# A change to a kernel

A Trainium2 kernel in raw Bass. Each change is traced through the code before it is run; then its result is given, and at the end why.

## The inputs

From the reference program:

~~~python
kernel_name = 'mk_flamingo_gated_d2_seqx_r4_f7d096'
~~~

The reference program's inputs, by name, type and shape:

~~~text
x: float32 [1, 2048, 256]
ctx_2048: float32 [1, 1601, 512]
mask_BxS2_if0: int32 [1, 1601]
mask_BxS2_ik0: int32 [1, 1601]
g_xattn: float32 [2]
g_ffn: float32 [2]
L0_xattn_W_in: float32 [256, 256]
L0_xattn_b_in: float32 [256]
L0_xattn_g_res: float32 [256]
L0_xattn_g_init: float32 [512]
L0_ffn_router_w: float32 [256, 8]
L0_ffn_router_b: float32 [8]
L0_ffn_w1: float32 [8, 256, 2048]
L0_ffn_w2: float32 [8, 1024, 256]
L1_xattn_b: float32 [1]
L1_ffn_rw1: float32 [256, 1024]
L1_ffn_rb1: float32 [1024]
L1_ffn_rw2: float32 [1024, 8]
L1_ffn_rb2: float32 [8]
L1_ffn_w1: float32 [8, 256, 1024]
L1_ffn_b1: float32 [8, 1024]
L1_ffn_w2: float32 [8, 1024, 256]
L1_ffn_b2: float32 [8, 256]
~~~

## The kernel

This version passes the check below. Parts that the changes do not touch are left out, as marked.

~~~python
from contextlib import ExitStack
import numpy as np
import concourse.bass as bass
from concourse import mybir
F32 = mybir.dt.float32
F32R = mybir.dt.float32r
I32 = mybir.dt.int32
U32 = mybir.dt.uint32
BF16 = mybir.dt.bfloat16
ALU = mybir.AluOpType
ACT = mybir.ActivationFunctionType
AX = mybir.AxisListType
P = 128
D = 256
T = 2048
NC = T // P
S2 = 1601
NK = 13
REM = S2 - 12 * P
E = 8
FF = 1024
NT0 = T // P + E - 1
NT1 = 2 * T // P + E - 1
EPS = 1e-5
MASKED = -1e30
BEYOND = -3e38
C_ID, C_L, C_L2, C_U, C_ONE = 0, 128, 256, 384, 512
C_SEG, C_IO8, C_IOT, C_TP, C_SEG16 = 640, 896, 904, 944, 960
C_PAD, C_LAST, C_UI, C_I128 = 1088, 1089, 1090, 1218
C_SEL = 1346
C_N = 1354
SMN = 3048
def constants():
    c = np.zeros((P, C_N), np.float32)
    dt = -np.log(-np.expm1(-0.001))
    a = np.exp(-dt)
    j = np.arange(P)
    gap = (j[None, :] - j[:, None]).astype(np.float64)
    c[:, C_ID:C_ID + P] = np.eye(P)
    c[:, C_L:C_L + P] = np.where(gap >= 0, np.power(a, np.maximum(gap, 0)), 0.0)
    c[:, C_L2:C_L2 + P] = np.power(a, np.minimum(gap + P, 60.0))
    c[:, C_U:C_U + P] = gap > 0
    c[:, C_ONE:C_ONE + P] = 1.0
    seg = np.ones((E, 32), np.float32)
    seg[:, 0] = 0.0
    c[:, C_SEG:C_SEG + E * 32] = seg.reshape(-1)
    c[:, C_SEG16:C_SEG16 + E * 16] = seg[:, :16].reshape(-1)
    c[:, C_IO8:C_IO8 + E] = np.arange(E)
    c[:, C_IOT:C_IOT + 40] = np.arange(40)
    c[:, C_TP:C_TP + NC] = np.arange(NC)[None, :] * P + j[:, None] + 1
    c[REM:, C_PAD] = BEYOND
    c[P - 1, C_LAST] = 1.0
    c[:, C_UI:C_UI + P] = gap >= 0
    c[:, C_I128:C_I128 + P] = j[None, :]
    c[:, C_SEL:C_SEL + E] = j[:, None] % 32 == np.arange(E)[None, :]
    return c
class Chain:
    def __init__(self, sem):
        self.sem, self.n = sem, 0
    def step(self, e, made):
        self.n += 1
        made.then_inc(self.sem, 1)
        e.wait_ge(self.sem, self.n)
def build(nc, cst, x, ctx_2048, plen, kmask, g_xattn, g_ffn, W_in, b_in, g_res, g_init, rw0, rb0, w01, w02,
          att_b, rw1, rb1, rw2, rb2, w11, w12, b12, out):
    es = ExitStack()
    with es:
        def sb(name, shape, dt=F32):
            return es.enter_context(nc.sbuf_tensor(name, shape, dt))[:, :]
        def sem(name):
            return es.enter_context(nc.semaphore(name))
        X = sb("X", [P, NC * D]).rearrange("p (c d) -> p c d", d=D)
        WS = [sb(f"WS{i}", [P, 6144]) for i in range(2)]
        KS = sb("KS", [P, E * NK * P], F32R).rearrange("p (h k) -> p h k", h=E)
        V = sb("V", [P, NK * D]).rearrange("p (c d) -> p c d", d=D)
        Z0 = sb("Z0", [P, 4096])
        Z1 = sb("Z1", [P, 4096])
        QS = [sb(f"QS{i}", [P, 2048], F32R).rearrange("p (h q) -> p h q", h=4) for i in range(2)]
        AK = [sb(f"AK{i}", [P, 1024], F32R).rearrange("p (h c) -> p h c", h=8) for i in range(2)]
        AU = [sb(f"AU{i}", [P, 512], F32R).rearrange("p (h c) -> p h c", h=4) for i in range(2)]
        MBH = sb("MBH", [P, 2 * NK], F32R)
        CT = sb("CT", [P, C_N])
        SM = sb("SM", [P, SMN])
        SI = sb("SI", [P, 168], I32)
        CK = Z1[:, 0:NK * D].rearrange("p (c d) -> p c d", d=D)
        PQ = es.enter_context(nc.psum_tensor("PQ", [P, 2048], F32))[:, :]
        PB = [PQ[:, 512 * i:512 * i + 512] for i in range(4)]
        PB += [es.enter_context(nc.psum_tensor(f"PB{i}", [P, 512], F32))[:, :] for i in range(4, 8)]
        def scratch(name, rows):
            return nc.dram_tensor(name, [rows, D], F32, kind="Internal").ap()
        dep_d, xn0, xn1, yd = (scratch(n, r) for n, r in (
            ("dep_d", NK * P), ("xn0", P + T), ("xn1", P + T), ("yd", P + T)))
        at = [0]
        def sm(n):
            at[0] += n
            assert at[0] <= SMN, at[0]
            return SM[:, at[0] - n:at[0]]
        ident, ones = CT[:, C_ID:C_ID + P], CT[:, C_ONE:C_ONE + P]
        gates, tg, attb, gres = sm(4), sm(4), sm(1), sm(2)
        rw0s, rb0s, rb1s, rb2s = sm(16), sm(8), sm(8), sm(8)
        ssk, ssv, rs, mb = sm(NK), sm(NK), sm(NK), sm(NK)
        st6, mv, rst, rst2, nh = sm(NC * 6), sm(NC * 2), sm(NC), sm(NC), sm(16)
        flag = sm(4)
        lg, la, OH = sm(NC * E), sm(NC * E), sm(2 * NC * E)
        inc, rk = sm(2 * NC * E), sm(2 * NC * E)
        m1, m2, pr, tt, pos = sm(NC), sm(NC), sm(2 * NC), sm(NC), sm(2 * NC)
        nti, bi, bas, far = sm(E), sm(E), sm(E), sm(E)
        tile, lane, tabp, row = sm(2 * NC), sm(2 * NC), sm(40), sm(2 * NC)
        mxx, sc7 = sm(40), sm(280)
        VW = V.rearrange("p c d -> p (c d)")
        plugi, posi, eidi, ntii, mski = SI[:, 0:16], SI[:, 16:48], SI[:, 48:88], SI[:, 88:96], SI[:, 96:109]
        tabi = SI[:, 128:168]
        leni, poi, poh = SI[:, 109:122], SI[:, 56:69], SI[:, 69:82]
        lenf, vv, hi, lo = sm(NK), sm(NK), sm(NK), sm(NK)
        hst, cn, wrp = sm(NC), sm(NC), sm(4)
        hoh = sm(NK * NC).rearrange("p (j c) -> p j c", c=NC)
        LOH = Z0[:, 2304:2304 + NK * P].rearrange("p (j q) -> p j q", q=P)
        iota128 = CT[:, C_I128:C_I128 + P]
        Win = Z0[:, 0:512].rearrange("p (k n) -> p k n", k=2)
        gIB, bIB = Z0[:, 512:768], Z0[:, 768:1024]
        U3 = [Z0[:, 1024 + 256 * i:1280 + 256 * i] for i in range(3)]
        DR = [Z0[:, 1792 + 256 * i:2048 + 256 * i] for i in range(2)]
        zero = Z1[:, 3584:3840]
        HIN = [WS[1][:, 256 * i:256 * i + 256] for i in range(4)]
        HT = [WS[1][:, 1024 + 256 * i:1280 + 256 * i] for i in range(4)]
        DG = [WS[1][:, 2048 + 256 * i:2304 + 256 * i] for i in range(4)]
        XN, XT = HIN, HT
        FXL = [Z0[:, 256 * i:256 * i + 256] for i in range(2)] + [Z1[:, 3328:3584], Z1[:, 3840:4096]]
        FXT = [Z0[:, 512 + 256 * i:768 + 256 * i] for i in range(2)]
        FS = [Z0[:, 1024 + 512 * i:1536 + 512 * i] for i in range(4)]
        FY = [Z0[:, 3072 + 256 * i:3328 + 256 * i] for i in range(2)]
        FB = [Z0[:, 3584 + 256 * i:3840 + 256 * i] for i in range(2)]
        RW1 = Z0[:, 0:2048].rearrange("p (k n) -> p k n", k=2)
        QT = [Z0[:, 2048 + 128 * i:2176 + 128 * i] for i in range(2)]
        REC, OT = Z0[:, 2304:2816], Z0[:, 2816:3328]
        MP = [Z0[:, 3328 + 16 * i:3344 + 16 * i] for i in range(2)]
        MX = Z0[:, 3360:3364]
        RT = Z0[:, 3368:3384]
        GR0 = [WS[1][:, 2048 + 256 * i:2304 + 256 * i] for i in range(NC)]
        PT = [Z1[:, 512 * i:512 * i + 512] for i in range(8)]
        PT += [WS[0][:, 2048 + 512 * i:2560 + 512 * i] for i in range(8)]
        ACC = [WS[i][:, 0:2048] for i in range(2)]
        PIECE = 402
        XR = [WS[1][:, 5120 + 256 * i:5376 + 256 * i] for i in range(4)]
        XG = [WS[1][:, o:o + 1024].rearrange("p (k q) -> p k q", k=2) for o in (2048, 3072, 4096, 0)]
        HR = [Z1[:, 512 * i:512 * i + 512] for i in range(8)]
        RW2 = VW[:, 2560:2816].rearrange("p (f e) -> p f e", e=32)
        LT = Z0[:, 2048:2560]
# ... lines 149 to 167 left out
        v_xn, t_xn, a_xt, t_lg = sem("v_xn"), sem("t_xn"), sem("a_xt"), sem("t_lg")
        v_la, a_ex, v_oh, t_rank, v_slot, t_tab, v_tab, v_eid = (
            [sem(f"{n}{l}") for l in range(2)] for n in ("v_la", "a_ex", "v_oh", "t_rank", "v_slot", "t_tab", "v_tab", "v_eid"))
        v_flag, t_flag, v_mbh, v_ka, t_ka = (sem(n) for n in ("v_flag", "t_flag", "v_mbh", "v_ka", "t_ka"))
        t_tr, a_tr, t_up, t_down, v_y = (
# ... lines 173 to 177 left out
            sem(n) for n in ("t_s", "a_p", "p_acc", "t_v", "a_ot", "a_rec", "t_rec", "v_rt", "t_ot", "v_ot", "v_x3"))
        t_xr, v_xr, v_xg, t_hr, a_hr, t_lm, v_lt, t_lt = (
            sem(n) for n in ("t_xr", "v_xr", "v_xg", "t_hr", "a_hr", "t_lm", "v_lt", "t_lt"))
        vc = Chain(sem("v_own"))
        pc = Chain(sem("p_own"))
        def slot_table(l):
            nt, cc = (NT0, NT1)[l], NC * (1 + l)
            lanes = WS[1][:, 4096 - cc * P:4096].rearrange("p (q n) -> p q n", n=P)
            hot = WS[1][:, 4096:4096 + cc * nt].rearrange("p (q t) -> p q t", t=nt)
            vals = (WS[1][:, 4608:4608 + 2 * cc * nt] if l == 0 else VW[:, 0:2 * cc * nt])
            return lanes, hot, vals.rearrange("p (q s t) -> p q s t", s=2, t=nt)
        bank_of = {}
        def landed(i, slots):
            return 16 * (i // slots + 1)
        def val_done(n, kc, hh):
            before = 80 * n + 4 * kc + 4 * max(0, (kc - 1) // 2)
            return before + hh + (5 if kc and kc % 2 == 0 else 1)
        def acc_done(n, kc, hh):
            return 24 * n + 4 * (max(kc, 1) // 2) + hh + 1
        def on_pool(kc):
            return kc == 0 or kc % 2 == 1
        def interleaved(maxima, scores, values, attended, turned_out, into_x, prepared):
            side = iter(())
# ... lines 201 to 226 left out
        def _(e):
            def turned(ring, key, ins, done):
                b = ring["banks"][ring["n"] % len(ring["banks"])]
                ring["n"] += 1
                bank_of[key] = b
                if ring["free"].get(b):
                    e.wait_ge(*ring["free"][b])
                ring["free"][b] = done
                for i, v in enumerate(ins):
                    t = e.transpose(PB[b][:, i * P:i * P + P], v, ident)
                return t
# ... lines 238 to 290 left out
                        e.wait_ge(v_x1, NC)
                    e.matmul(PB[6][:, b * E:b * E + E], XT[b % 4][:, 0:P], rw0s[:, 0:E], start=True, stop=False)
                    e.matmul(PB[6][:, b * E:b * E + E], XT[b % 4][:, P:2 * P], rw0s[:, E:2 * E], start=False,
                             stop=True).then_inc(t_lg, 1)
            def ranks(l):
                n = E * NC * (1 + l)
                e.wait_ge(v_oh[l], 1)
                e.matmul(PB[4][:, 0:n], CT[:, C_U:C_U + P], OH[:, 0:n], start=True, stop=True)
                e.matmul(PB[5][:, 0:n], ones, OH[:, 0:n], start=True, stop=True).then_inc(t_rank[l], 1)
            def tables(l):
                nt, cc = (NT0, NT1)[l], NC * (1 + l)
                lanes, _, vals = slot_table(l)
                for q in range(cc):
                    if q % 8 == 0:
                        e.wait_ge(v_slot[l], q // 8 + 1)
                    t = e.matmul(PB[6][:, 0:2 * nt], lanes[:, q, :], vals[:, q, :, :].rearrange("p s t -> p (s t)"),
                                 start=q == 0, stop=q == cc - 1)
                t.then_inc(t_tab[l], 1)
            ranks(0)
            tables(0)
            e.wait_ge(v_flag, 1)
            e.matmul(PB[4][0:1, 0:P], flag[:, 0:1], ident, start=True, stop=True).then_inc(t_flag, 1)
            e.wait_ge(v_flag, 2)
            e.matmul(PB[4][:, 0:1], CT[0:1, C_ONE:C_ONE + P], flag[0:1, 1:2], start=True, stop=True).then_inc(t_flag, 1)
            def experts(l, nt, ring, extra):
                up_n = 2 * FF if l == 0 else FF
                def turn_x(i):
                    e.wait_ge(d_xl[l][i % 4], landed(i, 4))
                    turned(ring, ("x", l, i), [FXL[i % 4][:, k * P:k * P + P] for k in range(2)],
                           (a_tr[l], ring["n"] + 1)).then_inc(t_tr[l], 1)
                    bank_of["xt", l, i] = ring["n"]
                def up(c):
# ... lines 323 to 329 left out
                    if l == 1 and c >= 4:
                        e.wait_ge(a_h, c - 3)
                    for part in range(2 - l):
                        bank = PB[2 * (c % 2) + part] if l == 0 else PB[c % 4]
                        for j in range(4):
                            o = part * FF + (4 * n + j) * P
                            for k in range(2):
                                t = e.matmul(bank[:, j * P:j * P + P], w[:, k, o:o + P], FXT[i % 2][:, k * P:k * P + P],
                                             start=k == 0, stop=k == 1)
                        t.then_inc(t_up[l], 1)
                def down(c):
                    i, n = divmod(c, 2)
                    w = WS[i % 2][:, 4096:6144].rearrange("p (c n) -> p c n", c=8)
                    y = PB[6 + i % 2][:, 0:D]
                    e.wait_ge((v_h, a_h)[l], c + 1)
                    if n == 0:
                        e.wait_ge(d_down[l][i % 2], landed(i, 2))
                        if i >= 2:
                            e.wait_ge(v_y[l], i - 1)
                    for j in range(4):
                        t = e.matmul(y, FS[c % 4][:, j * P:j * P + P], w[:, 4 * n + j, :],
                                     start=n == 0 and j == 0, stop=n == 1 and j == 3)
                    t.then_inc(t_down[l], 1)
                turn_x(0)
# ... lines 354 to 362 left out
            def keys(c):
                if c % 2 == 0 and 1 <= c // 2 <= NK:
                    k = c // 2 - 1
                    e.wait_ge(v_ka, k + 1)
                    for f in range(2):
                        t = turned(ring0, ("k", k, f), [AK[k % 2][:, 4 * f + h, :].bitcast(F32) for h in range(4)],
                                   (a_tr[0], ring0["n"] + 1))
                        t.then_inc(t_tr[0], 1)
                        bank_of["kt", k, f] = ring0["n"]
# ... lines 372 to 376 left out
                def turn_q(t4):
                    j = 4 * n + t4
                    e.wait_ge(p_q, j + 1)
                    turned(ring, ("q", j), [AK[j % 2][:, h, :].bitcast(F32) for h in range(4)],
                           (a_q, j + 1)).then_inc(t_q, 1)
                def turn_m(t4):
                    j = 4 * n + t4
                    e.wait_ge(v_m, j + 1)
                    turned(ring, ("m", j), [AU[j % 2][:, h, :].bitcast(F32) for h in range(4)],
                           (a_m, j + 1)).then_inc(t_m, 1)
# ... lines 387 to 408 left out
            def scores(n, kc, hh):
                g = 52 * n + 4 * kc + hh
                if kc == 0 and hh == 0:
                    e.wait_ge(a_m, 4 * n + 4)
                if g >= 3:
                    e.wait_ge(a_p, g - 2)
                e.matmul(PB[g % 3], KS[:, 4 * (n % 2) + hh, kc * P:kc * P + P], QS[n % 2][:, hh, :],
                         start=True, stop=True).then_inc(t_s, 1)
            def summed(n, kc, start, stop, src):
                for hh in range(4):
                    e.matmul(PB[7][32 * hh:32 * hh + 32, :], ones[:, 0:32], src(hh), start=start, stop=stop,
                             tile_position=(0, 32 * hh)).then_inc(t_v, 1)
# ... lines 421 to 437 left out
            def turned_out(n):
                e.wait_ge(a_rec, n + 1)
                for j in range(4):
                    t = e.transpose(PB[7][:, j * P:j * P + P], REC[:, j * P:j * P + P], ident)
                t.then_inc(t_rec, 1)
                e.wait_ge(a_ot, n + 1)
                turned(ring, ("o", n), [OT[:, j * P:j * P + P] for j in range(4)], (v_ot, n + 1)).then_inc(t_ot, 1)
            for _ in maxima(0):
                pass
            def prepared(c):
                e.wait_ge(v_xr, c + 1)
                turned(ring, ("xr", c), [XR[c % 4][:, k * P:k * P + P] for k in range(2)],
                       (v_xg, c + 1)).then_inc(t_xr, 1)
            interleaved(maxima, scores, values, lambda n: None, turned_out, lambda n, part: None, prepared)
            def hidden(m):
                g, f = divmod(m, 8)
                if f == 0:
                    e.wait_ge(v_xg, 4 * g + 4)
                if m == 0:
                    e.wait_ge(d_rw1, 16)
                    e.wait_ge(a_p, 416)
                if m >= 3:
                    e.wait_ge(a_hr, m - 2)
                for k in range(2):
                    t = e.matmul(PB[m % 3], RW1[:, k, f * P:f * P + P], XG[g][:, k, :], start=k == 0, stop=k == 1)
                t.then_inc(t_hr, 1)
            def partial_logits(h):
                g, half = divmod(h, 2)
                e.wait_ge(a_hr, 4 * h + 4)
                if h == 0:
                    e.wait_ge(d_rw2, 16)
                    e.wait_ge(a_ot, 8)
                if half == 0 and g:
                    e.wait_ge(v_lt, g)
                for j in range(4):
                    t = e.matmul(PB[6][32 * j:32 * j + 32, :], RW2[:, 4 * half + j, :], HR[(4 * h + j) % 8],
                                 start=half == 0, stop=half == 1, tile_position=(0, 32 * j))
                t.then_inc(t_lm, 1)
            def logits_of(g):
                e.wait_ge(v_lt, g + 1)
                if g == 0:
                    e.wait_ge(v_rt, 8)
                for t4 in range(4):
                    c = 4 * g + t4
                    t = e.matmul(PB[7][:, c * E:c * E + E], LT[:, t4 * P:t4 * P + P], CT[:, C_SEL:C_SEL + E], start=True,
                                 stop=True)
                t.then_inc(t_lt, 1)
# ... lines 485 to 500 left out
        def _(e):
            def stats(c):
                vc.step(e, e.bn_stats(st6[:, 6 * c:6 * c + 6], X[:, c, :]))
                e.bn_aggr(mv[:, 2 * c:2 * c + 2], st6[:, 6 * c:6 * c + 6]).then_inc(vc.sem, 1)
                vc.n += 1
            def inv_std(a=0, b=NC):
                e.wait_ge(vc.sem, vc.n)
                e.tensor_scalar(rst[:, a:b], var[:, a:b], EPS, None, ALU.add).then_inc(v_pw, 1)
# ... lines 509 to 527 left out
            e.tensor_tensor(LOH, lo.unsqueeze(2).broadcast_to([P, NK, P]),
                            iota128.unsqueeze(1).broadcast_to([P, NK, P]), ALU.is_equal).then_inc(v_loh, 1)
            e.wait_ge(t_plg, 2)
            e.tensor_copy(hst, PB[3][:, 0:NC]).then_inc(v_hst, 1)
# ... lines 532 to 543 left out
            vc.step(e, e.tensor_scalar(tt, tt, 0.0, None, ALU.max))
            e.tensor_copy(plugi, tt).then_inc(v_plug, 1)
            e.wait_ge(d_ctx, 80)
            e.wait_ge(a_ss, 2 * NK)
# ... lines 548 to 551 left out
            def evac_dep(c):
                e.wait_ge(t_dep, c + 1)
                if c >= 2:
                    e.wait_ge(d_dep[c % 2], landed(c - 2, 2))
                e.tensor_tensor(DR[c % 2], PB[6 + c % 2][:, 0:D], bIB, ALU.add).then_inc(v_dep, 1)
# ... lines 557 to 593 left out
            def route(l, rb, nt, logits):
                picks = 1 + l
                cc = NC * picks
                n = E * cc
                l3, a3 = (v.rearrange("p (c e) -> p c e", e=E) for v in (lg, la))
                iota = CT[:, C_IO8:C_IO8 + E].unsqueeze(1).broadcast_to([P, NC, E])
                oh = OH[:, 0:n].rearrange("p (e c) -> p c e", e=E)
                def pick(k, m, done=None):
                    vc.step(e, e.tensor_reduce(m, l3, AX.X, ALU.max))
                    vc.step(e, e.tensor_tensor(a3, l3, m.unsqueeze(2).broadcast_to([P, NC, E]), ALU.is_lt))
                    vc.step(e, e.scalar_tensor_tensor(a3, a3, 100.0, iota, ALU.mult, ALU.add))
                    vc.step(e, e.tensor_reduce(tt, a3, AX.X, ALU.min))
                    vc.step(e, e.tensor_tensor(oh[:, k * NC:(k + 1) * NC, :], iota,
                                               tt.unsqueeze(2).broadcast_to([P, NC, E]), ALU.is_equal))
                vc.step(e, e.tensor_tensor(l3, logits, rb.unsqueeze(1).broadcast_to([P, NC, E]), ALU.add))
                pick(0, m1)
                if picks == 1:
                    e.tensor_tensor(a3, l3, m1.unsqueeze(2).broadcast_to([P, NC, E]), ALU.subtract).then_inc(v_la[l], 1)
                    e.wait_ge(a_ex[l], 1)
                    vc.step(e, e.tensor_reduce(pr[:, 0:NC], a3, AX.X, ALU.add))
                    vc.step(e, e.reciprocal(pr[:, 0:NC], pr[:, 0:NC]))
                else:
                    vc.step(e, e.scalar_tensor_tensor(l3, oh[:, 0:NC, :], -3.0e38, l3, ALU.mult, ALU.add))
                    pick(1, m2)
                    e.tensor_tensor(tt, m2, m1, ALU.subtract).then_inc(v_la[l], 1)
                    e.wait_ge(a_ex[l], 1)
                    vc.step(e, e.tensor_scalar(m1, tt, 1.0, None, ALU.add))
                    vc.step(e, e.reciprocal(pr[:, 0:NC], m1))
                    vc.step(e, e.tensor_tensor(pr[:, NC:2 * NC], pr[:, 0:NC], tt, ALU.mult))
                e.tensor_scalar(pr[:, 0:cc], pr[:, 0:cc], tg[:, 2 + l:3 + l], None, ALU.mult).then_inc(v_oh[l], 1)
                e.wait_ge(t_rank[l], 1)
                seg = CT[:, C_SEG:C_SEG + n] if picks == 2 else CT[:, C_SEG16:C_SEG16 + n]
                vc.step(e, e.tensor_tensor_scan(inc[:, 0:n], seg, PB[5][:, 0:n], 0.0, ALU.mult, ALU.add))
                vc.step(e, e.tensor_tensor(rk[:, 0:n], inc[:, 0:n], PB[5][:, 0:n], ALU.subtract))
                vc.step(e, e.tensor_tensor(rk[:, 0:n], rk[:, 0:n], PB[4][:, 0:n], ALU.add))
                last = inc[:, 0:n].rearrange("p (e c) -> p e c", e=E)[:, :, cc - 1]
                vc.step(e, e.tensor_scalar(ntii, last, float(P - 1), None, ALU.add))
                vc.step(e, e.tensor_single_scalar(ntii, ntii, 7, ALU.arith_shift_right))
                vc.step(e, e.tensor_scalar(nti, ntii, 1.0, -1.0, ALU.max, ALU.add))
                vc.step(e, e.tensor_tensor_scan(bi, ones[:, 0:E], nti, 0.0, ALU.mult, ALU.add))
                vc.step(e, e.tensor_tensor(bas, bi, nti, ALU.subtract))
                vc.step(e, e.tensor_scalar(bas, bas, float(P), float(7 * P), ALU.mult, ALU.add))
                vc.step(e, e.scalar_tensor_tensor(far, CT[:, C_IO8:C_IO8 + E], float(P), bas, ALU.mult, ALU.subtract))
                r3 = rk[:, 0:n].rearrange("p (e c) -> p e c", e=E)
                i3 = inc[:, 0:n].rearrange("p (e c) -> p e c", e=E)
                vc.step(e, e.scalar_tensor_tensor(i3, r3, float(P), far.unsqueeze(2).broadcast_to([P, E, cc]), ALU.is_lt,
                                                  ALU.mult))
                vc.step(e, e.tensor_tensor(r3, r3, bas.unsqueeze(2).broadcast_to([P, E, cc]), ALU.add))
                vc.step(e, e.tensor_tensor(rk[:, 0:n], rk[:, 0:n], inc[:, 0:n], ALU.add))
                vc.step(e, e.tensor_tensor(rk[:, 0:n], rk[:, 0:n], OH[:, 0:n], ALU.mult))
                vc.step(e, e.tensor_reduce(pos[:, 0:cc], rk[:, 0:n].rearrange("p (e c) -> p c e", e=E), AX.X, ALU.add))
                vc.step(e, e.tensor_copy(posi[:, 0:cc], pos[:, 0:cc]))
                vc.step(e, e.tensor_single_scalar(posi[:, 0:cc], posi[:, 0:cc], 7, ALU.arith_shift_right))
                vc.step(e, e.tensor_copy(tile[:, 0:cc], posi[:, 0:cc]))
                vc.step(e, e.scalar_tensor_tensor(lane[:, 0:cc], tile[:, 0:cc], -float(P), pos[:, 0:cc], ALU.mult, ALU.add))
                lanes, hot, vals = slot_table(l)
                if l == 1:
                    for i in range(4):
                        e.wait_ge(d_xn[1][i], landed(NC - 1, 4))
                vc.step(e, e.tensor_tensor(hot, CT[:, C_IOT:C_IOT + nt].unsqueeze(1).broadcast_to([P, cc, nt]),
                                           tile[:, 0:cc].unsqueeze(2).broadcast_to([P, cc, nt]), ALU.is_equal))
                for k in range(picks):
                    vc.step(e, e.tensor_tensor(row[:, k * NC:(k + 1) * NC], CT[:, C_TP:C_TP + NC],
                                               lane[:, k * NC:(k + 1) * NC], ALU.subtract))
                e.scalar_tensor_tensor(vals[:, :, 0, :], row[:, 0:cc].unsqueeze(2).broadcast_to([P, cc, nt]),
                                       float(P - 1), hot, ALU.add, ALU.mult)
                e.tensor_tensor(vals[:, :, 1, :], hot, pr[:, 0:cc].unsqueeze(2).broadcast_to([P, cc, nt]), ALU.mult)
                for q in range(0, cc, 8):
                    e.tensor_tensor(lanes[:, q:q + 8, :], iota128.unsqueeze(1).broadcast_to([P, 8, P]),
                                    lane[:, q:q + 8].unsqueeze(2).broadcast_to([P, 8, P]), ALU.is_equal).then_inc(v_slot[l], 1)
                nd = nt - E
                b7 = sc7[:, 0:nd * 7].rearrange("p (t e) -> p t e", e=7)
                vc.step(e, e.tensor_tensor(b7, CT[:, C_IOT:C_IOT + nd].unsqueeze(2).broadcast_to([P, nd, 7]),
                                           bi[:, 0:7].unsqueeze(1).broadcast_to([P, nd, 7]), ALU.is_ge))
                vc.step(e, e.tensor_reduce(mxx[:, 0:nd], b7, AX.X, ALU.add))
                e.tensor_copy(eidi[:, E:nt], mxx[:, 0:nd]).then_inc(v_eid[l], 1)
                e.wait_ge(t_tab[l], 1)
                e.tensor_scalar(tabi[:, 0:nt], PB[6][:, 0:nt], CT[:, C_TP:C_TP + 1], -1.0, ALU.add,
                                ALU.add).then_inc(v_tab[l], 1)
                e.tensor_copy(tabp[:, 0:nt], PB[6][:, nt:2 * nt]).then_inc(v_tab[l], 1)
            inv_std()
            e.wait_ge(p_pw, 4)
            for c in range(NC):
                if c >= 4:
                    e.wait_ge(t_xn, c - 3)
                    e.wait_ge(d_xn[0][c % 4], landed(c - 4, 4))
                e.tensor_scalar(XN[c % 4], X[:, c, :], mean[:, c:c + 1], rst[:, c:c + 1], ALU.subtract,
                                ALU.mult).then_inc(v_xn, 1)
            e.wait_ge(t_lg, NC)
            route(0, rb0s, NT0, PB[6][:, 0:NC * E].rearrange("p (c e) -> p c e", e=E))
            vc.step(e, e.tensor_scalar(mb[:, 0:NK], mski, -MASKED, MASKED, ALU.mult, ALU.add))
            vc.step(e, e.tensor_scalar(mb[:, 0:NK], mb[:, 0:NK], attb[:, 0:1], None, ALU.add))
            vc.step(e, e.tensor_tensor(mb[:, 12:13], mb[:, 12:13], CT[:, C_PAD:C_PAD + 1], ALU.add))
            vc.step(e, e.tensor_copy(MBH[:, 0:NK], mb))
            vc.step(e, e.tensor_tensor(MBH[:, NK:2 * NK], mb, MBH[:, 0:NK].bitcast(F32), ALU.subtract))
            vc.step(e, e.tensor_copy(ssk, mski))
            e.tensor_reduce(flag[:, 0:1], ssk, AX.X, ALU.max).then_inc(v_flag, 1)
# ... lines 691 to 695 left out
            def experts(l, nt, extra):
                def gated(c):
                    h = FS[c % 4]
                    e.wait_ge(t_up[l], 2 * c + 2)
                    e.wait_ge(a_silu, c + 1)
                    e.tensor_tensor(h, h, PB[2 * (c % 2) + 1], ALU.mult).then_inc(v_h, 1)
                def out_row(i):
                    y = PB[6 + i % 2][:, 0:D]
                    e.wait_ge(t_down[l], 2 * i + 2)
                    if i >= 2:
                        e.wait_ge(d_y[l][i % 2], landed(i - 2, 2))
                    if l == 0:
                        e.tensor_scalar(FY[i % 2], y, tabp[:, i:i + 1], None, ALU.mult).then_inc(v_y[l], 1)
                    else:
                        e.wait_ge(d_bias[i % 2], landed(i, 2))
                        vc.step(e, e.tensor_tensor(FY[i % 2], y, FB[i % 2], ALU.add))
                        e.tensor_scalar(FY[i % 2], FY[i % 2], tabp[:, i:i + 1], None, ALU.mult).then_inc(v_y[l], 1)
                for c in range(2 * nt + 1):
                    if c < 2 * nt and l == 0:
# ... lines 715 to 718 left out
            def keys(c):
                if c % 2 == 1 and c // 2 < NK:
# ... lines 721 to 733 left out
                    e.wait_ge(vc.sem, vc.n)
                    e.tensor_tensor(a[:, :, 64:96], k3, a[:, :, 0:32].bitcast(F32), ALU.subtract).then_inc(v_ka, 1)
            experts(0, NT0, keys)
            def added(c):
                e.wait_ge(d_yd[c // 4], 16)
                e.tensor_tensor(X[:, c, :], X[:, c, :], GR0[c], ALU.add).then_inc(v_x2, 1)
                e.wait_ge(v_x2, c + 1)
                stats(c)
            def query_norms(a, b):
                e.tensor_scalar(rst2[:, a:b], rst[:, a:b], flag[:, 2:3], None, ALU.mult).then_inc(v_qn, 1)
            def split(j):
                au = AU[j % 2]
                mp = MP[j % 2].rearrange("p (h s) -> p h s", s=4)
                e.wait_ge(v_pc, 16 * j + 16)
                if j >= 2:
                    e.wait_ge(t_m, j - 1)
                e.tensor_reduce(MX, mp, AX.X, ALU.max)
                vc.step(e, e.tensor_reduce(au[:, :, 97:98], mp, AX.X, ALU.max))
                e.tensor_tensor(au[:, :, 99:100], MX.unsqueeze(2), au[:, :, 97:98].bitcast(F32),
                                ALU.subtract).then_inc(v_m, 1)
            def maxima(n):
                yield
# ... lines 756 to 769 left out
            def rest_of_x(piece):
                if piece % 3 == 0 and piece < 36:
                    added(4 + piece // 3)
                if piece == 36:
                    inv_std(4, NC)
                if piece == 43:
                    e.wait_ge(p_pw, 6)
                    query_norms(4, NC)
            def into_x(n, part):
                qg, hf = divmod(n, 2)
                v = X[:, 4 * qg:4 * qg + 4, hf * P:hf * P + P]
# ... lines 781 to 783 left out
                elif part == 1:
                    e.wait_ge(t_ot, n + 1)
                    e.wait_ge(v_rt, n + 1)
                    e.tensor_tensor(OT.rearrange("p (g d) -> p g d", d=32),
                                    PB[bank_of["o", n]].rearrange("p (g d) -> p g d", d=32),
                                    RT.unsqueeze(2).broadcast_to([P, 16, 32]), ALU.mult).then_inc(v_ot, 1)
                elif part == 2:
                    e.wait_ge(v_ot, n + 1)
# ... lines 792 to 803 left out
            def normed(c):
                if c == 0:
                    e.wait_ge(p_pw, 7)
                if c == 12:
                    e.wait_ge(p_pw, 8)
                if c >= 4:
                    e.wait_ge(t_xr, c - 3)
                    e.wait_ge(d_xn[1][c % 4], landed(c - 4, 4))
                e.tensor_scalar(XR[c % 4], X[:, c, :], mean[:, c:c + 1], rst[:, c:c + 1], ALU.subtract,
                                ALU.mult).then_inc(v_xr, 1)
            def grouped(c):
                e.wait_ge(t_xr, c + 1)
                e.tensor_copy(XG[c // 4][:, :, c % 4 * P:c % 4 * P + P],
                              PB[bank_of["xr", c]][:, 0:D].rearrange("p (k q) -> p k q", k=2)).then_inc(v_xg, 1)
            def prepared(c):
                if c == 0:
                    inv_std(0, 12)
                    normed(0)
                if c < 11:
                    normed(c + 1)
                grouped(c)
# ... lines 825 to 829 left out
            def partial(g):
                e.wait_ge(t_lm, 2 * g + 2)
                if g:
                    e.wait_ge(t_lt, g)
                e.tensor_copy(LT, PB[6]).then_inc(v_lt, 1)
# ... lines 835 to 845 left out
        def _(e):
            e.dma_start(CT, cst).then_inc(d_cst, 16)
            e.dma_start(CK[:, 0:12, :], ctx_2048[0:12 * P, 0:D].rearrange("(c p) d -> p c d", p=P)).then_inc(d_ctx, 16)
            e.wait_ge(v_pad, 2)
# ... lines 850 to 855 left out
            for l, buf in ((0, xn0), (1, xn1)):
                e.dma_start(buf[0:P, :], zero).then_inc(d_zero[l], 16)
            e.activation(tg, gates, ACT.Tanh).then_inc(a_tg, 1)
            e.wait_ge(d_ctx, 80)
            for c in range(NK):
# ... lines 861 to 875 left out
            def experts(l, nt, extra):
                def turn_x(i):
                    e.wait_ge(t_tr[l], bank_of["xt", l, i])
                    if i >= 2:
                        e.wait_ge(t_up[l], (2 - l) * 2 * (i - 1))
                    e.activation(FXT[i % 2], PB[bank_of["x", l, i]][:, 0:D], ACT.Copy).then_inc(a_tr[l], 1)
                def gated(c):
                    i, n = divmod(c, 2)
                    e.wait_ge(t_up[l], 2 * c + 1 if l == 0 else c + 1)
                    if c >= 4:
                        e.wait_ge(t_down[l], c - 3)
# ... lines 887 to 901 left out
            def keys(c):
                if c % 2 == 0 and 1 <= c // 2 <= NK:
                    k = c // 2 - 1
                    for f in range(2):
                        e.wait_ge(t_tr[0], bank_of["kt", k, f])
                        e.activation(KS[:, 4 * f:4 * f + 4, k * P:k * P + P],
                                     PB[bank_of["k", k, f]].rearrange("p (h k) -> p h k", h=4),
                                     ACT.Copy).then_inc(a_tr[0], 1)
# ... lines 910 to 912 left out
                def turn_q(t4):
                    j = 4 * n + t4
                    e.wait_ge(t_q, j + 1)
                    if n >= 2 and t4 == 0:
                        e.wait_ge(t_s, 52 * (n - 1))
                    e.activation(q[:, :, t4 * P:t4 * P + P], PB[bank_of["q", j]].rearrange("p (h k) -> p h k", h=4),
                                 ACT.Copy).then_inc(a_q, 1)
                def turn_m(t4):
                    j = 4 * n + t4
                    e.wait_ge(t_m, j + 1)
                    e.activation(q[96:128, :, t4 * P:t4 * P + P],
                                 PB[bank_of["m", j]][96:128, :].rearrange("p (h k) -> p h k", h=4),
                                 ACT.Copy).then_inc(a_m, 1)
# ... lines 926 to 935 left out
            def scores(n, kc, hh):
                g = 52 * n + 4 * kc + hh
                e.wait_ge(t_s, g + 1)
                if g >= 16:
                    m, rest = divmod(g - 16, 52)
                    k, h = divmod(rest, 4)
                    e.wait_ge(t_v, val_done(m, k, h))
                    if on_pool(k):
                        e.wait_ge(p_acc, acc_done(m, k, h))
                e.activation(PT[g % 16], PB[g % 3], ACT.Exp).then_inc(a_p, 1)
            def attended(n):
                e.wait_ge(t_v, 80 * n + 80)
                if n:
                    e.wait_ge(v_x3, n)
                e.activation(OT, PB[6], ACT.Copy).then_inc(a_ot, 1)
                e.activation(REC, PB[7], ACT.Copy).then_inc(a_rec, 1)
# ... lines 952 to 960 left out
            e.wait_ge(v_la[1], 1)
            e.activation(tt, tt, ACT.Exp).then_inc(a_ex[1], 1)
            experts(1, NT1, lambda c: None)
        @block.gpsimd
        def _(e):
# ... lines 966 to 978 left out
            def power(v, n):
                e.wait_ge(v_pw, n)
                e.tensor_tensor(v, v, nh[:, 0:v.shape[1]], ALU.pow).then_inc(p_pw, 1)
# ... lines 982 to 993 left out
            def experts(l, nt, xn, into, **add):
                def fetch(i):
                    if i >= 4:
                        e.wait_ge(t_tr[l], bank_of["xt", l, i - 4])
                    e.indirect_dma_start(FXL[i % 4], None, xn, bass.IndirectOffsetOnAxis(
                        ap=tabi[:, i:i + 1].bitcast(U32), axis=0)).then_inc(d_xl[l][i % 4], 16)
                def give(i):
                    e.wait_ge(v_y[l], i + 1)
                    if i:
                        e.wait_ge(d_y[l][(i - 1) % 2], landed(i - 1, 2))
                    e.indirect_dma_start(into, bass.IndirectOffsetOnAxis(ap=tabi[:, i:i + 1].bitcast(U32), axis=0),
                                         FY[i % 2], None, **add).then_inc(d_y[l][i % 2], 16)
                e.wait_ge(v_tab[l], 2)
                for z in d_zero:
                    e.wait_ge(z, 16)
                for i in range(4):
                    e.wait_ge(d_xn[l][i], landed(NC - 1, 4))
                for i in range(4):
                    fetch(i)
                for i in range(nt):
                    give(i)
                    if i + 4 < nt:
                        fetch(i + 4)
            experts(0, NT0, xn0, yd)
            def queries(j):
                n, t4 = divmod(j, 4)
# ... lines 1020 to 1022 left out
                q3 = qt.rearrange("p (h d) -> p h d", h=4)
                e.wait_ge(v_qn, 2 if qg else 1)
                if j < 2:
                    e.wait_ge(t_tr[0], bank_of["kt", NK - 1, 1])
# ... lines 1027 to 1033 left out
                pc.step(e, e.tensor_copy(a[:, 0:4, 0:32], q3))
                e.tensor_tensor(a[:, 0:4, 32:64], q3, a[:, 0:4, 0:32].bitcast(F32), ALU.subtract).then_inc(p_q, 1)
            power(rst[:, 0:4], 5)
            for j in range(6):
                queries(j)
            def maxima(n):
                yield
                for t4 in range(4):
                    for i in range(16):
                        if n == 1 and t4 == 2 and i == 5:
                            power(rst[:, 4:NC], 6)
                        if i == (12 if n == 1 and t4 == 2 else 6) and 4 * n + t4 + 2 < 32:
                            queries(4 * n + t4 + 2)
                        yield
# ... lines 1048 to 1066 left out
            for i in range(2):
                e.wait_ge(d_y[1][i], landed(NT1 - 1 - (NT1 - 1 - i) % 2, 2))
        @block.sync
        def _(e):
# ... lines 1071 to 1087 left out
            def experts(l, nt, w_up, w_down, free):
                up_n = 4 * FF if l == 0 else 2 * FF + 8
                regs = {}
                def row(i, n):
                    return bass.ds(regs[i] * n, n) if i >= E else slice(i * n, i * n + n)
                def load_up(i):
                    if i >= 2:
                        e.wait_ge(t_up[l], (2 - l) * 2 * (i - 1))
                        if l == 1:
                            e.wait_ge(a_h, 2 * (i - 1))
                    if i >= E:
                        if i == E:
                            e.wait_ge(v_eid[l], 1)
                        regs[i] = e.value_load(eidi[0:1, i:i + 1], min_val=0, max_val=E - 1)
                    e.dma_start(WS[i % 2][:, 0:up_n], w_up[row(i, P), :]).then_inc(d_up[l][i % 2], 16)
                def load_down(i):
                    if i >= 2:
                        e.wait_ge(t_down[l], 2 * (i - 2) + 2)
                    e.dma_start(WS[i % 2][:, 4096:6144], w_down[row(i, P), :]).then_inc(d_down[l][i % 2], 16)
                    if l == 1:
                        if i >= 2:
                            e.wait_ge(v_y[l], i - 1)
                        e.dma_start(FB[i % 2], b12[row(i, 1), :].partition_broadcast(P)).then_inc(d_bias[i % 2], 16)
                for i in range(2):
                    free(i)
# ... lines 1113 to 1124 left out
            def free0(i):
                if i == 1:
                    e.wait_ge(t_tab[0], 1)
                    e.wait_ge(d_xl[0][0], 16)
                    for k in range(4):
                        e.wait_ge(d_xn[0][k], landed(NC - 1, 4))
            experts(0, NT0, w01, w02, free0)
            for i in range(2):
                e.wait_ge(d_y[0][i], landed(NT0 - 1 - (NT0 - 1 - i) % 2, 2))
            for g in range(4):
                e.dma_start(WS[1][:, 2048 + 1024 * g:3072 + 1024 * g].rearrange("p (c d) -> p c d", d=D),
                            yd[P + 512 * g:P + 512 * g + 512, :].rearrange("(c p) d -> p c d", p=P)).then_inc(d_yd[g], 16)
            e.wait_ge(t_down[0], 2 * NT0)
            e.dma_start(RW1, rw1.rearrange("(k p) n -> p k n", p=P)).then_inc(d_rw1, 16)
            def finished(g):
                e.wait_ge(v_x3, 2 * g + 2)
                e.dma_start(out[P + 512 * g:P + 512 * g + 512, :].rearrange("(c p) d -> p c d", p=P),
                            X[:, 4 * g:4 * g + 4, :]).then_inc(d_res, 16)
            def stored(a, b):
                for c in range(a, b):
                    e.wait_ge(v_xr, c + 1)
                    e.dma_start(xn1[(c + 1) * P:(c + 2) * P, :], XR[c % 4]).then_inc(d_xn[1][c % 4], 16)
# ... lines 1147 to 1151 left out
            def free1(i):
                if i == 1:
                    stored(12, NC)
                    finished(3)
                    e.wait_ge(t_tab[1], 1)
                    e.wait_ge(d_xl[1][0], 16)
            experts(1, NT1, w11, w12, free1)
            e.wait_ge(d_res, 64)
            for i in range(2):
                e.wait_ge(d_y[1][i], landed(NT1 - 1 - (NT1 - 1 - i) % 2, 2))
def kernel(x, ctx_2048, mask_BxS2_if0, mask_BxS2_ik0, g_xattn, g_ffn, L0_xattn_W_in, L0_xattn_b_in, L0_xattn_g_res,
           L0_xattn_g_init, L0_ffn_router_w, L0_ffn_router_b, L0_ffn_w1, L0_ffn_w2, L1_xattn_b, L1_ffn_rw1,
# ... lines 1164 to 1166 left out
    def arr(a, *shape):
        return np.ascontiguousarray(np.asarray(a).reshape(shape))
    def by_partition(a, n):
        a = np.asarray(a).reshape(-1)
        r = np.zeros(n * P, a.dtype)
        r[:a.size] = a
        return np.ascontiguousarray(r.reshape(n, P).T)
    def blocks(w, k):
        w = np.asarray(w)
        return np.ascontiguousarray(w.reshape(E, k, P, -1).transpose(0, 2, 1, 3).reshape(E * P, -1))
# ... lines 1177 to 1204 left out
    for name, a in ins.items():
        arrays["in_" + name] = a
        args[name] = nc.dram_tensor("in_" + name, a.shape, mybir.dt.from_np(a.dtype), kind="ExternalInput").ap()
    out = nc.dram_tensor("out_0", (P + T, D), F32, kind="ExternalOutput").ap()
# ... lines 1209 to 1212 left out
~~~

## The check

Each version is built for the chip and then run in the instruction-level simulator with its race detector on. The run must end, and the outputs must be finite and agree with the reference within bounds. A version can fail by a data race, a semaphore race, a deadlock, NaN or inf, wrong values, a read of memory that it has not written, or a refusal by the build. The simulator fills memory that was never written with NaN and refuses most reads of bytes that still belong to an earlier tile.

## Change 1, to the kernel above

~~~diff
--- before.py
+++ after.py
@@ -29,7 +29,7 @@
 C_PAD, C_LAST, C_UI, C_I128 = 1088, 1089, 1090, 1218
 C_SEL = 1346
 C_N = 1354
-SMN = 3048
+SMN = 3080
 def constants():
     c = np.zeros((P, C_N), np.float32)
     dt = -np.log(-np.expm1(-0.001))
@@ -108,6 +108,8 @@
         tile, lane, tabp, row = sm(2 * NC), sm(2 * NC), sm(40), sm(2 * NC)
         mxx, sc7 = sm(40), sm(280)
         VW = V.rearrange("p c d -> p (c d)")
+        KSW = KS.rearrange("p h k -> p (h k)")
+        prh, prl = KSW[:, 8192:8192 + 2 * NC], sm(2 * NC)
         plugi, posi, eidi, ntii, mski = SI[:, 0:16], SI[:, 16:48], SI[:, 48:88], SI[:, 88:96], SI[:, 96:109]
         tabi = SI[:, 128:168]
         leni, poi, poh = SI[:, 109:122], SI[:, 56:69], SI[:, 69:82]
@@ -181,11 +183,11 @@
         vc = Chain(sem("v_own"))
         pc = Chain(sem("p_own"))
         def slot_table(l):
-            nt, cc = (NT0, NT1)[l], NC * (1 + l)
-            lanes = WS[1][:, 4096 - cc * P:4096].rearrange("p (q n) -> p q n", n=P)
-            hot = WS[1][:, 4096:4096 + cc * nt].rearrange("p (q t) -> p q t", t=nt)
-            vals = (WS[1][:, 4608:4608 + 2 * cc * nt] if l == 0 else VW[:, 0:2 * cc * nt])
-            return lanes, hot, vals.rearrange("p (q s t) -> p q s t", s=2, t=nt)
+            n, cc = (NT0, NT1)[l] + 1, NC * (1 + l)
+            lanes = KSW[:, 0:cc * P].rearrange("p (q n) -> p q n", n=P)
+            hot = WS[1][:, 4096:4096 + cc * n].rearrange("p (q t) -> p q t", t=n)
+            vals = KSW[:, 4096:4096 + 3 * cc * n].rearrange("p (q s t) -> p q s t", s=3, t=n)
+            return lanes, hot, vals
         bank_of = {}
         def landed(i, slots):
             return 16 * (i // slots + 1)
@@ -294,7 +296,7 @@
                              stop=True).then_inc(t_lg, 1)
             def ranks(l):
                 n = E * NC * (1 + l)
-                e.wait_ge(v_oh[l], 1)
+                e.wait_ge(v_oh[l], 1 + l)
                 e.matmul(PB[4][:, 0:n], CT[:, C_U:C_U + P], OH[:, 0:n], start=True, stop=True)
                 e.matmul(PB[5][:, 0:n], ones, OH[:, 0:n], start=True, stop=True).then_inc(t_rank[l], 1)
             def tables(l):
@@ -303,7 +305,7 @@
                 for q in range(cc):
                     if q % 8 == 0:
                         e.wait_ge(v_slot[l], q // 8 + 1)
-                    t = e.matmul(PB[6][:, 0:2 * nt], lanes[:, q, :], vals[:, q, :, :].rearrange("p s t -> p (s t)"),
+                    t = e.matmul(PB[6][:, 0:3 * nt + 3], lanes[:, q, :], vals[:, q, :, :].rearrange("p s t -> p (s t)"),
                                  start=q == 0, stop=q == cc - 1)
                 t.then_inc(t_tab[l], 1)
             ranks(0)
@@ -603,8 +605,9 @@
                     vc.step(e, e.tensor_tensor(a3, l3, m.unsqueeze(2).broadcast_to([P, NC, E]), ALU.is_lt))
                     vc.step(e, e.scalar_tensor_tensor(a3, a3, 100.0, iota, ALU.mult, ALU.add))
                     vc.step(e, e.tensor_reduce(tt, a3, AX.X, ALU.min))
-                    vc.step(e, e.tensor_tensor(oh[:, k * NC:(k + 1) * NC, :], iota,
-                                               tt.unsqueeze(2).broadcast_to([P, NC, E]), ALU.is_equal))
+                    e.tensor_tensor(oh[:, k * NC:(k + 1) * NC, :], iota,
+                                    tt.unsqueeze(2).broadcast_to([P, NC, E]), ALU.is_equal).then_inc(v_oh[l], 1)
+                    e.wait_ge(v_oh[l], k + 1)
                 vc.step(e, e.tensor_tensor(l3, logits, rb.unsqueeze(1).broadcast_to([P, NC, E]), ALU.add))
                 pick(0, m1)
                 if picks == 1:
@@ -620,7 +623,9 @@
                     vc.step(e, e.tensor_scalar(m1, tt, 1.0, None, ALU.add))
                     vc.step(e, e.reciprocal(pr[:, 0:NC], m1))
                     vc.step(e, e.tensor_tensor(pr[:, NC:2 * NC], pr[:, 0:NC], tt, ALU.mult))
-                e.tensor_scalar(pr[:, 0:cc], pr[:, 0:cc], tg[:, 2 + l:3 + l], None, ALU.mult).then_inc(v_oh[l], 1)
+                vc.step(e, e.tensor_scalar(pr[:, 0:cc], pr[:, 0:cc], tg[:, 2 + l:3 + l], None, ALU.mult))
+                vc.step(e, e.tensor_copy(prh[:, 0:cc], pr[:, 0:cc]))
+                e.tensor_tensor(prl[:, 0:cc], pr[:, 0:cc], prh[:, 0:cc].bitcast(F32), ALU.subtract)
                 e.wait_ge(t_rank[l], 1)
                 seg = CT[:, C_SEG:C_SEG + n] if picks == 2 else CT[:, C_SEG16:C_SEG16 + n]
                 vc.step(e, e.tensor_tensor_scan(inc[:, 0:n], seg, PB[5][:, 0:n], 0.0, ALU.mult, ALU.add))
@@ -650,17 +655,21 @@
                 if l == 1:
                     for i in range(4):
                         e.wait_ge(d_xn[1][i], landed(NC - 1, 4))
-                vc.step(e, e.tensor_tensor(hot, CT[:, C_IOT:C_IOT + nt].unsqueeze(1).broadcast_to([P, cc, nt]),
-                                           tile[:, 0:cc].unsqueeze(2).broadcast_to([P, cc, nt]), ALU.is_equal))
                 for k in range(picks):
                     vc.step(e, e.tensor_tensor(row[:, k * NC:(k + 1) * NC], CT[:, C_TP:C_TP + NC],
                                                lane[:, k * NC:(k + 1) * NC], ALU.subtract))
-                e.scalar_tensor_tensor(vals[:, :, 0, :], row[:, 0:cc].unsqueeze(2).broadcast_to([P, cc, nt]),
-                                       float(P - 1), hot, ALU.add, ALU.mult)
-                e.tensor_tensor(vals[:, :, 1, :], hot, pr[:, 0:cc].unsqueeze(2).broadcast_to([P, cc, nt]), ALU.mult)
                 for q in range(0, cc, 8):
-                    e.tensor_tensor(lanes[:, q:q + 8, :], iota128.unsqueeze(1).broadcast_to([P, 8, P]),
-                                    lane[:, q:q + 8].unsqueeze(2).broadcast_to([P, 8, P]), ALU.is_equal).then_inc(v_slot[l], 1)
+                    part = slice(q, q + 8)
+                    wide = [P, 8, nt + 1]
+                    vc.step(e, e.tensor_tensor(hot[:, part, :], CT[:, C_IOT:C_IOT + nt + 1].unsqueeze(1).broadcast_to(wide),
+                                               tile[:, part].unsqueeze(2).broadcast_to(wide), ALU.is_equal))
+                    e.scalar_tensor_tensor(vals[:, part, 0, :], row[:, part].unsqueeze(2).broadcast_to(wide),
+                                           float(P - 1), hot[:, part, :], ALU.add, ALU.mult)
+                    for k, half in ((1, prh.bitcast(F32)), (2, prl)):
+                        e.tensor_tensor(vals[:, part, k, :], hot[:, part, :],
+                                        half[:, part].unsqueeze(2).broadcast_to(wide), ALU.mult)
+                    e.tensor_tensor(lanes[:, part, :], iota128.unsqueeze(1).broadcast_to([P, 8, P]),
+                                    lane[:, part].unsqueeze(2).broadcast_to([P, 8, P]), ALU.is_equal).then_inc(v_slot[l], 1)
                 nd = nt - E
                 b7 = sc7[:, 0:nd * 7].rearrange("p (t e) -> p t e", e=7)
                 vc.step(e, e.tensor_tensor(b7, CT[:, C_IOT:C_IOT + nd].unsqueeze(2).broadcast_to([P, nd, 7]),
@@ -670,7 +679,8 @@
                 e.wait_ge(t_tab[l], 1)
                 e.tensor_scalar(tabi[:, 0:nt], PB[6][:, 0:nt], CT[:, C_TP:C_TP + 1], -1.0, ALU.add,
                                 ALU.add).then_inc(v_tab[l], 1)
-                e.tensor_copy(tabp[:, 0:nt], PB[6][:, nt:2 * nt]).then_inc(v_tab[l], 1)
+                vc.step(e, e.tensor_copy(tabp[:, 0:nt], PB[6][:, nt + 1:2 * nt + 1]))
+                e.tensor_tensor(tabp[:, 0:nt], PB[6][:, 2 * nt + 2:3 * nt + 2], tabp[:, 0:nt], ALU.add).then_inc(v_tab[l], 1)
             inv_std()
             e.wait_ge(p_pw, 4)
             for c in range(NC):
@@ -1003,7 +1013,7 @@
                         e.wait_ge(d_y[l][(i - 1) % 2], landed(i - 1, 2))
                     e.indirect_dma_start(into, bass.IndirectOffsetOnAxis(ap=tabi[:, i:i + 1].bitcast(U32), axis=0),
                                          FY[i % 2], None, **add).then_inc(d_y[l][i % 2], 16)
-                e.wait_ge(v_tab[l], 2)
+                e.wait_ge(v_tab[l], 1)
                 for z in d_zero:
                     e.wait_ge(z, 16)
                 for i in range(4):
~~~

### Trace

1. The hunks, in order.
   - `SMN` goes from 3048 to 3080.
   - New `KSW` is a flat F32R view of `KS`; `prh` is its columns 8192 to 8223; `prl` is 32 new columns of `SM`.
   - `slot_table` moves `lanes` and `vals` into `KSW`, makes `vals` three planes of nt+1, and widens `hot` in `WS[1]`.
   - `ranks` waits `v_oh[l]` at 1 + l.
   - `tables` writes `PB[6][:, 0:3 * nt + 3]`.
   - `pick` now increments `v_oh[l]` and waits on it; the probability scaling loses that increment and is followed by the split into `prh` and `prl`.
   - The slot loop builds `hot`, `vals` and `lanes` eight columns at a time.
   - `tabp` becomes a copy plus an add, both reading `PB[6]`; the second increment of `v_tab[l]` sits on the add.
   - The gpsimd `experts` waits `v_tab[l]` at 1 instead of 2.

2. Space. `sm` grows by 32 columns, exactly the rise of `SMN`. Bytes per partition: X 16384, WS 49152, KS 53248, V 13312, Z0 and Z1 32768, QS 16384, AK 8192, AU 4096, MBH 104, CT 5416, SM 12320, SI 672. The sum is 212048. The Trainium skill puts the usable size at about 208 KiB, so roughly 750 bytes remain. It fits on the printed allocations.

3. Column ranges. For l=0, nt=23, n=24, cc=16: `lanes` 0..2047, `vals` 4096..5247, `hot` 4096..4479 of `WS[1]`. For l=1, nt=39, n=40, cc=32: `lanes` 0..4095, `vals` 4096..7935, `hot` 4096..5375. `prh` at 8192 is clear of `vals`, and `KS` has 13312 columns. `C_IOT + 40` equals 944, the start of `C_TP`, so the widened iota is written constants. Output widths are 72 and 120 fp32, inside one bank, and all nt+1 columns of each plane are written before PE reads them.

4. Is `KSW` free in layer 0? The visible writers of `KS` are the ACT copies in `keys`, which wait `t_tr[0]` from transposes that PE issues after `tables(0)`. PE matmuls complete in program order, so the table reads precede those writes. DVE reads `prh` before `v_slot`, which PE waits on first. In layer 1 the last readers are `scores`; the logits feeding `route(1)` come from PE matmuls issued after them. The call site of `route(1)` is left out, but its logits cannot exist earlier.

5. Is `hot` in layer 1 over live data? It now ends at 5376, exactly the end of `XR[0]`, instead of 5344. The waits on `d_xn[1][i]` with `landed(NC - 1, 4)` still precede it, and PE's transposes of `XR` and matmuls of `XG[2]` come before the logits. Sync's refill of `WS[1]` waits `t_tab[1]`, which follows the last DVE read of `hot`. Closed.

6. `v_oh`. Layer 0 has one pick and PE waits 1; layer 1 has two and PE waits 2. All increments come from DVE and each is waited there in turn, so only one count meets each wait. `ranks` writes PB[4] and PB[5] earlier, while DVE and ACT work in SBUF only; DVE reads those banks after `t_rank`. `OH` is not rewritten in between.

7. Values. `lanes` holds 0 and 1. `row + 127` reaches 2048 - 0 + 127 = 2175, which needs 12 significant bits in F32R. The Trainium skill does not say how many bits that type keeps; the high/low split of `pr` is the scheme already used for keys and the mask. Nothing printed makes the index inexact, so this stays an uncertainty. Operand legality: the `tabp` add has one PSUM input and one SBUF input, which is allowed. The add reads the copy's result after a `vc.step`.

8. The lowered wait. `tabi` is written with the first `v_tab` increment, then the copy and the add run, the add giving the second. Gpsimd reads only `tabi`, so 1 suffices for its own data, and DVE issues the increments in order. What else did the wait at 2 order? The removed order covers the DVE reads of `PB[6]` for `tabp`: columns nt+1 and up in the copy, 2nt+2 and up in the add. The next user of bank 6 is PE's `down`, with `y = PB[6 + i % 2][:, 0:D]`, columns 0..255, covering both ranges.

9. Layer 0: `down(0)` waits `v_h` ≥ 1. `gated` on DVE makes that increment after `route(0)` has been issued, and chain steps for `mb` come between. The `tabp` reads are complete before `v_h`. Closed for layer 0.

10. Layer 1: `e.wait_ge((v_h, a_h)[l], c + 1)` selects `a_h`, raised by ACT. Back along the chain for c=0: `a_h` needs `t_up[1]`, which needs `FXT[0]`, hence `t_tr[1]`, hence `d_xl[1][0]` ≥ 16, hence gpsimd's `fetch(0)`, hence `v_tab[1]` ≥ 1. That is the increment on `tabi`, before the two `tabp` reads. Other waits of `down(0)`: `d_down[1][0]` comes from sync, whose visible waits are `t_tab[1]`, `d_xl` and PE counts; `v_y` is waited only for i ≥ 2. `v_eid[1]` precedes `t_tab`. DVE's own next visible step, `out_row(0)`, waits `t_down[1]` at 2, after `down(0)`.

11. So is there another edge from the `tabp` add to `down(0)`? In the printed lines none: no remaining wait asks `v_tab[1]` for 2. Parts of ACT's and PE's `experts` are left out, and an extra DVE-to-PE wait could sit there; none shows. A DMA of about two microseconds separates the accesses in practice, but that is no ordering. The pair is a DVE read and a TensorE write on one bank, which the skill lists as a collision the hardware neither stalls nor arbitrates, and also a write over bytes still to be read.

12. `tabp` itself, written and read by DVE: in layer 1 the `vc.step` on the `FY` add waits before the scaling that reads `tabp`, and in layer 0 chain steps intervene. Those reads are ordered; only bank 6 is open.

13. Weighing. The moved tables, counts, widths and space close. F32R precision of the row index is a lesser doubt. The strongest fault is the wait lowered to 1, which removes the only visible order between DVE's `tabp` reads of `PB[6]` and PE's first layer 1 `down`. A detector working from semaphore order should report it, so the forecast is a data race on PSUM bank 6, subject to the lines left out.

Verdict before the run: it fails with a data race (chance of passing: 30 in 100).

### Result

The version failed with a data race.

~~~text
PsumBankConflict: PSUM bank conflict (core 0): PE WRITE(PB6) and the earlier DVE READ(PB6) both use PSUM bank 6, partitions 0-31, and nothing orders them: the earlier instruction is DVE instruction #1202 and engine PE is only synchronized with DVE instructions through #1200.
Prior Instruction I-8993 : DVE TensorTensor wait:S[v_own]>=295 out=[dt.float32@SM_set+1515:[[3080, 128], [1, 39]]] in=[dt.float32@PB6_set+80:[[512, 128], [1, 39]], dt.float32@SM_set+1515:[[3080, 128], [1, 39]]] op=AluOpType.add  update:S[v_tab1]++1
Current Instruction I-5146 :  PE Matmult wait:S[d_down10]>=16 out=[dt.float32@PB6_set:[[512, 128], [1, 256]]] in=[dt.float32@WS0_set+4096:[[6144, 128], [1, 256]], dt.float32@Z0_set+1024:[[4096, 128], [1, 128]]] start_tensor_calc=True stop_tensor_calc=False tile_size=(128, 128) tile_position=(0, 0) 
~~~

## Trying a fix

Steps 10 and 11 found it: DVE #1202 is the `tabp` add reading `PB[6]` from column 80 with `v_tab1` incremented, PE is `down(0)`'s first matmul, and #1200 is the `tabi` write behind `v_tab[1]` at 1. Gpsimd must again wait for 2, so that `fetch(0)` carries both reads to PE.

~~~diff
--- before.py
+++ after.py
@@ -1014,5 +1014,5 @@
                     e.indirect_dma_start(into, bass.IndirectOffsetOnAxis(ap=tabi[:, i:i + 1].bitcast(U32), axis=0),
                                          FY[i % 2], None, **add).then_inc(d_y[l][i % 2], 16)
-                e.wait_ge(v_tab[l], 1)
+                e.wait_ge(v_tab[l], 2)
                 for z in d_zero:
                     e.wait_ge(z, 16)
~~~

The add carries the second increment of `v_tab[l]`, and the copy is waited for by its chain step. Both reads then precede `fetch(0)`, `d_xl`, PE's transpose, ACT's `FXT`, `t_up`, `a_h` and `down(0)`. Only two increments exist, so the wait can be met, and DVE needs nothing from gpsimd before them. No space changes. The remaining risk is a later conflict or wrong values from the F32R tables, hidden so far; it looks small. Chance of passing: 91 in 100.

The patched version passed the check.

The pass confirms that the restored order closes the reported conflict; the patched version was not run on a chip. The patch cures it with more order than needed: every `fetch`, also in layer 0, again waits for `tabp`. It gives up the lowered wait; a wait for `v_tab[1]` at 2 in PE's layer 1 `down`, before its first matmul, would also do. The forecast's "DVE needs nothing from gpsimd before them" is false: `e.wait_ge(p_pw, 4)` precedes `route(0)`, though gpsimd raises it before `experts`.

## Why change 1 failed

Two engines that use the same 32-partition quadrant of one PSUM bank need an order between them, even when the data that the waiting engine itself reads is ready. The rule comes from the message and, for the chip, from the Trainium skill's PSUM page. Before the change gpsimd's wait at 2 supplied that order indirectly. An indirect DMA, transposes and `up` matmuls lie between, so whether a chip overlaps the accesses is unclear and not run.

The trace in hindsight. The forecast was right. Steps 8, 10 and 11 decided it, and their conclusions hold. Step 10's list of sync's visible waits is too short: `free1` also waits for `v_xr` and `v_x3` through `stored` and `finished`, and the loads wait for `v_eid[1]` and, from i = 2, for `a_h` and `v_y`. None of these carries the `tabp` add to `down(0)`. The recounts agree: 212048 bytes with roughly 750 left, `vals` ending at 7935, `hot` at 5375, and `tabp` reads from columns 40 and 80. Step 11 rested partly on left-out lines of `experts`; the message confirms that no edge hides there. Step 7's doubt about F32R row indices is settled for the simulator, since the patched version keeps those lines and its outputs agree within the bounds.

To carry over. When a semaphore wait is lowered because its own engine needs less, list what later engines inherited through it, including reads of a PSUM bank that PE will reuse, and check each layer's path separately.
